# A change to a kernel

A Trainium2 kernel in raw Bass. Each change is traced through the code before it is run; then its result is given, and at the end why.

## The inputs

From the reference program:

~~~python
kernel_name = 'mk_audio_tower_d1_tok_audfeat512_r4_856cc3'
~~~

The reference program's inputs, by name, type and shape:

~~~text
x: float32 [16, 750, 128]
L0_tok_weight1: float32 [2, 128]
L0_attn_gamma: float32 [128]
L0_attn_beta: float32 [128]
L0_attn_wq: float32 [128, 128]
L0_attn_bq: float32 [128]
L0_attn_wk: float32 [128, 128]
L0_attn_bk: float32 [128]
L0_attn_wv: float32 [128, 128]
L0_attn_bv: float32 [128]
L0_attn_wp: float32 [128, 128]
L0_attn_bp: float32 [128]
L0_ffn_gate_w: float32 [128, 16]
L0_ffn_gate_b: float32 [16]
L0_ffn_shared_w1: float32 [128, 192]
L0_ffn_shared_b1: float32 [192]
L0_ffn_shared_w2: float32 [96, 128]
L0_ffn_shared_b2: float32 [128]
L0_ffn_shared_act: float32 [5]
L0_ffn_expert_w1: float32 [16, 128, 192]
L0_ffn_expert_b1: float32 [16, 192]
L0_ffn_expert_w2: float32 [16, 96, 128]
L0_ffn_expert_b2: float32 [16, 128]
L0_ffn_expert_act: float32 [16, 5]
~~~

## The kernel

This version passes the check below. Parts that the changes do not touch are left out, as marked.

~~~python
from contextlib import ExitStack
import concourse.bass as bass
from concourse import mybir
F32 = mybir.dt.float32
I32 = mybir.dt.int32
U32 = mybir.dt.uint32
BF16 = mybir.dt.bfloat16
ALU = mybir.AluOpType
ACT = mybir.ActivationFunctionType
AX = mybir.AxisListType.X
LN_EPS = 1e-5
GN_EPS = 1e-3
GN_GROUPS = 8
TOP_K = 2
class Turn:
    def __init__(self, c, m=None, step=1):
        self.c, self.m, self.step = c, m, step
        self.first = c if m is None else None
        self.n = c if m is None else m * step + c
        self.parity, self.half = self.place(2), self.round(2)
    def place(self, buffers):
        return self.c % buffers
    def round(self, buffers):
        return self.c // buffers if self.m is None else self.m * (self.step // buffers) + self.c // buffers
    def next(self):
        return Turn(self.c + 1, self.m, self.step)
    def reuses(self, buffers):
        return self.first is None or self.first >= buffers
def wait_done(eng, sem, per_turn, n, lag=0):
    value = (n + (1 - lag)) * per_turn
    if not isinstance(value, int) or value > 0:
        eng.wait_ge(sem, value)
def hold(eng, held):
    eng.sem_inc(held, 1)
class Steps:
    def __init__(self, sem, per_turn):
        self.sem, self.per_turn = sem, per_turn
    def begin(self, eng, n):
        self.eng, self.n, self.k = eng, n, 0
    def did(self, ins):
        ins.then_inc(self.sem, 1)
        self.k += 1
        assert self.k <= self.per_turn
    def settle(self):
        self.eng.wait_ge(self.sem, self.n * self.per_turn + self.k)
    def end(self):
        assert self.k == self.per_turn, (self.k, self.per_turn)
def audio_tower(nc, a, out):
    x = a["x"]
    B, ROWS, D = x.shape
    POOL = a["L0_tok_weight1"].shape[0]
    L = ROWS // POOL
    J = 3
    P = L // J
    E = a["L0_ffn_gate_w"].shape[1]
    HID = a["L0_ffn_shared_w2"].shape[0]
    N = B * L
    SCALE = float(D) ** -0.5
    XROW = POOL * D
    GC = D // GN_GROUPS
    assert P * J == L and D == 128 and P <= 128
    TILE = 256
    HALVES = TILE // 128
    NT = (TOP_K * N + E * (TILE - 1)) // TILE
    CAP = N + TILE
    PAD_ROW = E * CAP
    ROW = D + 2
    DEST, WEIGHT = D, D + 1
    SKIP = 1 << 20
    RING = 8
    ZRING = 4
    W2 = 2 * HID
    COLS = W2 + D
    B_G, U_ADD, ALPHA, ALPHA_B, G_LO, G_HI, U_LO, U_HI = range(COLS, COLS + 8)
    WP = COLS + 8
    with ExitStack() as ctx:
        def sb(name, shape, dt=F32):
            return ctx.enter_context(nc.sbuf_tensor(name, shape, dt))
        def sem(name):
            return ctx.enter_context(nc.semaphore(name))
        routed = nc.dram_tensor("routed", [E * CAP + TILE, ROW], F32, kind="Internal").ap()
        slots = nc.dram_tensor("slots", [TOP_K * N, D], F32, kind="Internal").ap()
        bank = [ctx.enter_context(nc.psum_tensor(f"bank{i}", [128, 512], F32)) for i in range(8)]
        ident = sb("ident", [128, 128])
        group_avg = sb("group_avg", [128, 128])
        before = sb("before", [128, 128], BF16)
        ones_bf = sb("ones_bf", [128, 128], BF16)
# ... lines 88 to 91 left out
        eps = sb("eps", [128, 2])
# ... lines 93 to 96 left out
        wq = sb("wq", [128, D])
        wk = sb("wk", [128, D])
# ... lines 99 to 102 left out
        vec = sb("vec", [128, 8])
        GAMMA, BETA, BQ, BK, BV, BQS = range(6)
# ... lines 105 to 114 left out
        nb1 = sb("nb1", [128, 2, J])
        nb2 = sb("nb2", [128, 2, J])
        h0 = sb("h0", [128, 2, J * D])
        st1 = sb("st1", [128, 2, J * 6])
        mv1 = sb("mv1", [128, 2, J * 2])
        rs1 = sb("rs1", [128, 2, 2 * J])
        ln1 = sb("ln1", [128, 2, J * D])
        gst = sb("gst", [128, 2, 8])
        gsm = sb("gsm", [128, 2, 2])
        gco = sb("gco", [128, 2, 12])
        hT = sb("hT", [128, 2, L])
        qT = sb("qT", [128, 2, L])
        kT = sb("kT", [128, 2, L])
        vs = sb("vs", [128, 2, J * D])
        nmax = sb("nmax", [128, 2, J])
        rsum = sb("rsum", [128, 2, J])
        rinv = sb("rinv", [128, 2, J])
        probs = sb("probs", [128, J, L])
        probsT = sb("probsT", [128, J, L])
        res = sb("res", [128, 2, J * D])
        h1 = sb("h1", [128, 2, J * D])
# ... lines 136 to 146 left out
        mask = sb("mask", [128, 2, J * E], BF16)
# ... lines 148 to 151 left out
        H1 = sb("H1", [128, B * J * D])
# ... lines 153 to 174 left out
        s_held_dve = sem("held_dve")
# ... lines 176 to 183 left out
        s_h0 = sem("pooled")
        ln1_stats = Steps(sem("ln1_stats"), 2 * J)
        ln1_rstd = Steps(sem("ln1_rstd"), 2)
        s_ln1 = sem("ln1_applied")
        s_lnT = sem("ln1_transposed")
        gn_stats = Steps(sem("gn_channel_stats"), 3)
        s_group = sem("gn_group_means")
        gn_var = Steps(sem("gn_variance"), 2)
        gn_rstd = Steps(sem("gn_rstd"), 2)
        gn_coef = Steps(sem("gn_coefficients"), 3)
        s_hT = sem("h_ready")
        s_q = sem("q_product")
        s_k = sem("k_product")
        s_v = sem("v_product")
        s_qkv = sem("qkv_in_sbuf")
        s_S = sem("scores")
        s_nmax = sem("row_maxima")
        s_exp = sem("probabilities")
        s_PT = sem("probabilities_transposed")
        s_PTs = sem("transposed_in_sbuf")
        s_O = sem("attention_out")
        s_hback = sem("h_token_major")
        s_res = sem("residual_ready")
        s_rinv = sem("row_sums_inverted")
        s_h1 = sem("h1_ready")
        s_h1kept = [sem(f"h1_kept{q}") for q in range(2)]
# ... lines 210 to 212 left out
        s_resid = sem("pooled_with_out_bias")
        s_nb1 = sem("ln1_offsets")
# ... lines 215 to 221 left out
        topw = Steps(sem("top_weights_and_mask"), 5)
        s_rank = sem("ranks")
# ... lines 224 to 255 left out
        def cols(t, b):
            return t[:, b.parity, :]
        psF, psG = bank[0], bank[0][:, 384:386]
        psQ, psK, psV = bank[1], bank[4], bank[3]
        psO = bank[3]
        psS = [bank[4], bank[5], bank[1]]
        psPT = [bank[6], bank[7]]
        psH = bank[5]
        psX = bank[2]
        psR = bank[2][:, 0:J * E]
        psTot = bank[2][:, J * E:(J + 1) * E]
# ... lines 267 to 269 left out
        N_CONST = 20
        N_PARAMS = 13
        N_EXPW = 10
        SETUP_ATTENTION = 5
        SETUP_ABS = 7
        TABLE_COLUMNS = 23
        CL = 2 * (E + 1)
        shared_pack = pack[:, E * WP:(E + 1) * WP]
        def w1_of(w, two):
            return w[:, 0:W2].rearrange("d (i two) -> d two i", two=2)[:, two, :]
# ... lines 280 to 283 left out
        def attention_iterations(eng, body):
            lo, hi = 3, B - 5
            assert (hi - lo) % 2 == 0
            def edge(i):
                body(*(Turn(n) if 0 <= n < B else None for n in (i + 3, i + 2, i + 1, i, i - 1, i - 2)))
            for i in range(-3, lo):
                edge(i)
            with eng.Fori(0, (hi - lo) // 2) as m:
                for i in (lo, lo + 1):
                    body(*(Turn(n, m, 2) for n in (i + 3, i + 2, i + 1, i, i - 1, i - 2)))
            for i in range(hi, B + 2):
                edge(i)
# ... lines 296 to 298 left out
            def edge(u):
                sh = Turn(u // 4) if u // 4 < B else None
                before_ = Turn(u // 4 - 1) if u % 4 == 0 and u > 0 and u // 4 <= B else None
                body(*(Turn(n) if 0 <= n < NT else None for n in (u, u - 1, u - 2, u - 3)), u % 4, sh, before_)
# ... lines 303 to 310 left out
        def batches(eng, body):
            for n in range(ZRING):
                body(Turn(n))
            with eng.Fori(0, (B - ZRING) // ZRING) as m:
                for n in range(ZRING, 2 * ZRING):
                    body(Turn(n, m, ZRING))
        def write_pads(eng, first):
            eng.wait_ge(s_ends, 1)
            for e in range(first, E, 2):
                r = eng.value_load(ends[0:1, e:e + 1], min_val=0, max_val=E * CAP - TILE)
                eng.dma_start(routed[bass.ds(r, TILE), :].rearrange("(p h) c -> p (h c)", h=HALVES), pads[:]).then_inc(s_pad, 16)
        def setup_dve_done(eng):
            eng.wait_ge(setup_dve.sem, setup_dve.per_turn)
# ... lines 324 to 334 left out
            def load_x(b):
                wait_done(sp, s_mul, 1, b.n, 2)
                sp.dma_start(xin[0:P, b.parity, :], x[bass.ds(b.n, 1)].rearrange("o (p r) d -> p (o r d)", p=P)).then_inc(s_x[b.parity], 16)
            def keep(a, b, c, d, k, r):
                if a:
                    if a.first == 0:
                        load_x(a)
                    if a.first != B - 1:
                        load_x(a.next())
                if k:
                    wait_done(sp, s_x2t, 1, k.n)
                    sp.dma_start(X2T[:, bass.ds(k.n * L, L)], cols(x2t, k)).then_inc(s_x2kept[k.parity], 16)
                if d:
                    wait_done(sp, s_h1, J, d.n)
                    sp.dma_start(H1[0:P, bass.ds(d.n * (J * D), J * D)], h1[0:P, d.parity, :]).then_inc(s_h1kept[d.parity], 16)
# ... lines 350 to 357 left out
            def load_tile(x, h, g, y, part, sh, shp):
                if x:
                    q = x.place(RING)
                    if x.reuses(RING):
                        sp.wait_ge(s_back[q], x.round(RING) * (16 * HALVES))
                    r = sp.value_load(where[0:1, bass.ds(x.n, 1)], min_val=0, max_val=PAD_ROW)
                    sp.dma_start(xs[:, q, :], routed[bass.ds(r, TILE), :].rearrange("(p h) c -> p (h c)", h=HALVES)).then_inc(s_xs[q], 16)
                    w = sp.value_load(where[0:1, bass.ds(x.n + 128, 1)], min_val=0, max_val=(E - 1) * WP)
                    sp.dma_start(wt[:, q, :], pack[:, bass.ds(w, WP)]).then_inc(s_xs[q], 16)
# ... lines 367 to 369 left out
            def load_slots(b):
                wait_done(sp, s_zz, 1, b.n, ZRING)
                q = b.place(ZRING)
                sp.dma_start(z[0:P, q], slots.rearrange("(s n) d -> n s d", s=TOP_K)[bass.ds(b.n * L, L)]
                             .rearrange("(p j) s d -> p s j d", p=P)).then_inc(s_z[q], 16)
            batches(sp, load_slots)
        @block.gpsimd
        def _(pool):
# ... lines 378 to 408 left out
            def rows_out(a, b, c, d, k, r):
# ... lines 410 to 434 left out
                if a:
                    wait_done(pool, s_h0, 1, a.n)
                    hold(pool, s_held_pool)
                    pool.tensor_tensor(H1[0:P, bass.ds(a.n * (J * D), J * D)].rearrange("p (j d) -> p j d", j=J), h0[0:P, a.parity, :].rearrange("p (j d) -> p j d", j=J),
                                       out_bias[0:P, :].unsqueeze(1).broadcast_to([P, J, D]), ALU.add).then_inc(s_resid, 1)
            attention_iterations(pool, rows_out)
            def scatter_tile(x, h, g, y, part, sh, shp):
                if y:
                    q = y.place(RING)
                    wait_done(pool, s_ys, HALVES, y.n)
                    hold(pool, s_held_pool)
                    for h in range(HALVES):
                        pool.indirect_dma_start(out=slots[:, :], out_offset=bass.IndirectOffsetOnAxis(ap=xs[:, q, h * ROW + DEST:h * ROW + DEST + 1].bitcast(I32), axis=0),
                                                in_=ys[:, q, h * D:(h + 1) * D], in_offset=None,
                                                bounds_check=TOP_K * N - 1, oob_is_err=False).then_inc(s_back[q], 16)
            tile_iterations(pool, scatter_tile)
            def add_slots(b):
                q = b.place(ZRING)
                pool.wait_ge(s_z[q], (b.round(ZRING) + 1) * 16)
                wait_done(pool, s_fin, 1, b.n, 2)
                pool.tensor_tensor(zz[0:P, b.parity, :], z[0:P, q, 0], z[0:P, q, 1], ALU.add).then_inc(s_zz, 1)
            batches(pool, add_slots)
        @block.tensor
        def _(pe):
            pe.wait_ge(s_const, N_CONST)
            pe.wait_ge(s_params, 16 * N_PARAMS)
            pe.transpose(bank[0][:, 0:D], wv[:], ident[:]).then_inc(s_setup_pe, 1)
            pe.wait_ge(setup_dve.sem, 2)
            pe.matmul(bank[1][:, 0:D], wvT[:], wp[:], start=True, stop=True)
            pe.matmul(bank[1][:, D:2 * D], bv_cols[:], wp[:], start=True, stop=True).then_inc(s_setup_pe, 1)
            pe.wait_ge(setup_dve.sem, SETUP_ATTENTION)
            def body(a, b, c, d, k, r):
                if r:
                    wait_done(pe, topw.sem, topw.per_turn, r.n)
                    mk = mask[0:P, r.parity, :]
                    for j in range(J):
# ... lines 471 to 473 left out
                    for j in range(J):
                        last = pe.matmul(psTot[:, :], ones_bf[0:P, :], mk[:, j * E:(j + 1) * E], start=(j == 0), stop=(j == J - 1))
                    last.then_inc(s_rank, 1)
                if d:
                    def transpose_probs(j):
                        pe.wait_ge(s_exp, d.n * J + (j + 1))
                        if j == 2:
                            pe.wait_ge(s_PTs, d.n * J + 1)
                        elif d.reuses(1):
                            pe.wait_ge(s_PTs, d.n * J - j)
                        for i in range(J):
                            last = pe.transpose(psPT[j % 2][0:P, i * P:(i + 1) * P], probs[0:P, j, i * P:(i + 1) * P], ident[0:P, 0:P])
                        last.then_inc(s_PT, 1)
                    def attend(j):
                        wait_done(pe, s_PTs, 1, d.n * J + j)
                        if j == 0:
                            wait_done(pe, s_qkv, 3, *((c.n,) if c else (d.n,)))
                        for i in range(J):
                            last = pe.matmul(psO[0:P, j * D:(j + 1) * D], probsT[0:P, j, i * P:(i + 1) * P], vs[0:P, d.parity, i * D:(i + 1) * D],
                                             start=(i == 0), stop=(i == J - 1))
                        last.then_inc(s_O, 1)
                    transpose_probs(0)
                    transpose_probs(1)
                    wait_done(pe, s_exp, J, d.n)
                    for j in range(J):
                        last = pe.transpose(psH[0:P, j * D:(j + 1) * D], hT[:, d.parity, j * P:(j + 1) * P], ident[:])
                    last.then_inc(s_hback, 1)
                if c:
                    wait_done(pe, s_hT, 1, c.n)
                    wait_done(pe, s_exp, J, c.n, 1)
                    pe.matmul(psQ[:, 0:L], wq[:], cols(hT, c), start=True, stop=True).then_inc(s_q, 1)
                    pe.matmul(psK[:, 0:L], wk[:], cols(hT, c), start=True, stop=True).then_inc(s_k, 1)
                if d:
                    transpose_probs(2)
                if c:
                    wait_done(pe, s_h1, J, c.n, 2)
                    for j in range(J):
                        last = pe.matmul(psV[0:P, j * D:(j + 1) * D], hT[:, c.parity, j * P:(j + 1) * P], wvp[:], start=True, stop=True)
                    last.then_inc(s_v, 1)
                if b:
                    wait_done(pe, s_ln1, J, b.n)
                    wait_done(pe, s_hT, 1, b.n, 1)
                    for j in range(J):
                        last = pe.transpose(psF[:, j * P:(j + 1) * P], ln1[0:P, b.parity, j * D:(j + 1) * D], ident[0:P, 0:P])
                    last.then_inc(s_lnT, 1)
                if k:
                    wait_done(pe, s_ln2, J, k.n)
                    if k.reuses(1):
                        pe.wait_ge(place.sem, (k.n - 1) * place.per_turn + 2)
                    for j in range(J):
                        last = pe.transpose(psX[:, j * P:(j + 1) * P], xrow[0:P, k.parity, j * TOP_K * ROW:j * TOP_K * ROW + D], ident[0:P, 0:P])
                    last.then_inc(s_x2T, 1)
                if d:
                    attend(0)
                    attend(1)
                if b:
                    wait_done(pe, gn_stats.sem, gn_stats.per_turn, b.n)
                    pe.matmul(psG, group_avg[:], gst[:, b.parity, 6:8], start=True, stop=True).then_inc(s_group, 1)
                if d:
                    attend(2)
                if k:
                    wait_done(pe, s_x2t, 1, k.n)
                    for j in range(J):
                        last = pe.matmul(psL[0:P, j * E:(j + 1) * E], x2t[:, k.parity, j * P:(j + 1) * P], gate_w[:], start=True, stop=True)
                    last.then_inc(s_gate, 1)
                if c:
                    wait_done(pe, s_qkv, 3, c.n)
                    wait_done(pe, s_res, 1, c.n, 1)
                    for j in range(J):
                        pe.matmul(psS[j][0:P, 0:L], qT[:, c.parity, j * P:(j + 1) * P], cols(kT, c), start=True, stop=True).then_inc(s_S, 1)
            attention_iterations(pe, body)
            pe.wait_ge(s_expw, 16 * N_EXPW)
            wait_done(pe, place.sem, place.per_turn, B - 1)
            b1v = b1[:].rearrange("e (i two) -> e two i", two=2)
            for two in range(2):
                last = pe.transpose(bank[2][0:HID, two * 32:two * 32 + E + 1], b1v[:, two, :], ident[0:E + 1, 0:E + 1])
            last.then_inc(s_setup_pe, 1)
            pe.wait_ge(table.sem, TABLE_COLUMNS)
            pe.matmul(where_row, tab[:, 0:1], ident[:], start=True, stop=True)
            pe.matmul(where_exp, tab[:, 1:2], ident[:], start=True, stop=True).then_inc(s_row, 1)
            for q in range(2):
                pe.wait_ge(s_x2kept[q], 16 * (B // 2))
            setup_dve_done(pe)
            wait_done(pe, table.sem, table.per_turn, 0)
            def tile(x, h, g, y, part, sh, shp):
                if h:
# ... lines 560 to 562 left out
                    for two in range(2):
                        last = pe.matmul(psHid[h.parity][0:HID, two * TILE:(two + 1) * TILE], w1_of(wt[:, q, :], two), xt[:, h.parity, :], start=True, stop=True)
                    last.then_inc(s_hid, 1)
                if x:
                    q = x.place(RING)
                    pe.wait_ge(s_xs[q], (x.round(RING) + 1) * 32)
                    wait_done(pe, s_xt, 1, x.n, 2)
                    for k in range(HALVES):
                        last = pe.transpose(psXT[x.parity][:, k * 128:(k + 1) * 128], xs[:, q, k * ROW:k * ROW + D], ident[:])
                    last.then_inc(s_xT, 1)
                if y:
                    q = y.place(RING)
# ... lines 575 to 594 left out
        def _(act):
# ... lines 596 to 609 left out
            act.wait_ge(setup_dve.sem, SETUP_ATTENTION)
            def rstd(steps, b, out_ln, out_rstd, var, scale, eps_col):
                steps.begin(act, b.n)
                steps.did(act.activation(out_ln, var, ACT.Ln, scale=scale, bias=eps_col))
                steps.settle()
                steps.did(act.activation(out_rstd, out_ln, ACT.Exp, scale=-0.5))
                steps.end()
            def ln_apply(b, dst, copies, stride, src, nb, rs, done):
                for j in range(J):
                    o = dst[0:P, b.parity, j * copies * stride:(j + 1) * copies * stride].rearrange("p (s c) -> p s c", s=copies)[:, :, 0:D]
                    i = src[0:P, b.parity, j * D:(j + 1) * D].unsqueeze(1).broadcast_to([P, copies, D])
                    act.activation(o, i, ACT.Identity, scale=rs[0:P, b.parity, J + j:J + j + 1], bias=nb[0:P, b.parity, j:j + 1]).then_inc(done, 1)
            def body(a, b, c, d, k, r):
                def copy_probs(j):
                    wait_done(act, s_PT, 1, d.n * J + j)
                    if d.reuses(1):
                        act.wait_ge(s_O, (d.n - 1) * J + (j + 1))
                    act.activation(probsT[0:P, j, :], psPT[j % 2][0:P, 0:L], ACT.Copy).then_inc(s_PTs, 1)
                if d:
                    copy_probs(0)
                    copy_probs(1)
                if k:
                    wait_done(act, s_nb2, 1, k.n)
                    if k.reuses(2):
                        act.wait_ge(s_scat[k.parity], k.half * (16 * J * TOP_K))
                    ln_apply(k, xrow, TOP_K, ROW, h1, nb2, rs2, s_ln2)
                if c:
                    wait_done(act, s_q, 1, c.n)
                    act.activation(cols(qT, c), psQ[:, 0:L], ACT.Identity, scale=SCALE, bias=vec[:, BQS:BQS + 1]).then_inc(s_qkv, 1)
                    wait_done(act, s_k, 1, c.n)
                    act.activation(cols(kT, c), psK[:, 0:L], ACT.Identity, bias=vec[:, BK:BK + 1]).then_inc(s_qkv, 1)
                if d:
                    copy_probs(2)
                if c:
                    wait_done(act, s_v, 1, c.n)
                    act.activation(vs[0:P, c.parity, :], psV[0:P, 0:J * D], ACT.Copy).then_inc(s_qkv, 1)
                if k:
                    wait_done(act, s_x2T, 1, k.n)
                    if k.reuses(2):
                        act.wait_ge(s_x2kept[k.parity], k.half * 16)
                    act.activation(cols(x2t, k), psX[:, 0:L], ACT.Copy).then_inc(s_x2t, 1)
                if a:
                    wait_done(act, ln1_stats.sem, ln1_stats.per_turn, a.n)
                    rs = rs1[0:P, a.parity, :]
                    rstd(ln1_rstd, a, rs[:, 0:J], rs[:, J:2 * J], mv1[0:P, a.parity, :].rearrange("p (j s) -> p s j", s=2)[:, 1, :], 1.0, eps[0:P, 0:1])
                if b:
                    wait_done(act, gn_var.sem, gn_var.per_turn, b.n)
                    g = gco[:, b.parity, :]
                    rstd(gn_rstd, b, g[:, 1:2], g[:, 2:3], g[:, 0:1], -1.0, eps[:, 1:2])
                if a:
                    wait_done(act, s_nb1, 1, a.n)
                    ln_apply(a, ln1, 1, D, h0, nb1, rs1, s_ln1)
                if b:
                    wait_done(act, gn_coef.sem, gn_coef.per_turn, b.n)
                    act.activation(cols(hT, b), psF[:, 0:L], ACT.Identity, scale=g[:, 3:4], bias=g[:, 5:6]).then_inc(s_hT, 1)
                if d:
                    wait_done(act, ln2_stats.sem, ln2_stats.per_turn, d.n)
                    rs = rs2[0:P, d.parity, :]
                    rstd(ln2_rstd, d, rs[:, 0:J], rs[:, J:2 * J], mv2[0:P, d.parity, :].rearrange("p (j s) -> p s j", s=2)[:, 1, :], 1.0, eps[0:P, 0:1])
                if k:
                    wait_done(act, topk.sem, topk.per_turn, k.n)
                    act.activation(gap[0:P, k.parity, J:2 * J], gap[0:P, k.parity, 0:J], ACT.Exp).then_inc(s_gap, 1)
                if c:
                    for j in range(J):
                        wait_done(act, s_nmax, 1, c.n * J + j)
                        if c.reuses(1):
                            act.wait_ge(s_PT, (c.n - 1) * J + (j + 1))
                        act.activation(probs[0:P, j, :], psS[j][0:P, 0:L], ACT.Exp, bias=nmax[0:P, c.parity, j:j + 1],
                                       accum_out=rsum[0:P, c.parity, j:j + 1]).then_inc(s_exp, 1)
            attention_iterations(act, body)
            write_pads(act, 1)
            act.wait_ge(setup_dve.sem, SETUP_ABS)
            act.activation(soft[:, 2 * CL:3 * CL], soft[:, CL:2 * CL], ACT.Exp).then_inc(s_soft, 1)
            act.wait_ge(s_soft, 1)
            act.activation(soft[:, 3 * CL:4 * CL], soft[:, 2 * CL:3 * CL], ACT.Ln, bias=1.0).then_inc(s_soft, 1)
            act.preload_act_table_set("sigmoid_and_others")
            setup_dve_done(act)
            def tile(x, h, g, y, part, sh, shp):
                if x:
                    wait_done(act, s_xT, 1, x.n)
                    wait_done(act, s_hid, 1, x.n, 2)
                    act.activation(xt[:, x.parity, :], psXT[x.parity][:, 0:TILE], ACT.Copy).then_inc(s_xt, 1)
                if y:
                    q = y.place(RING)
# ... lines 694 to 696 left out
                    for k in range(HALVES):
                        act.activation(ys[:, q, k * D:(k + 1) * D], psY[y.parity][:, k * D:(k + 1) * D], ACT.Copy,
                                       scale=xs[:, q, k * ROW + WEIGHT:k * ROW + WEIGHT + 1]).then_inc(s_ys, 1)
                if h:
                    w = wt[:, h.place(RING), :]
# ... lines 702 to 711 left out
            def store(b):
                wait_done(act, s_fin, 1, b.n)
                act.dma_start(out[bass.ds(b.n, 1)].rearrange("o (p j) d -> p (o j d)", p=P), fin[0:P, b.parity, :]).then_inc(s_out[b.parity], 16)
# ... lines 715 to 718 left out
        def _(dve):
# ... lines 720 to 732 left out
            assert setup.k == SETUP_ATTENTION
            def ln_stats(steps, b, src, st, mv):
                steps.begin(dve, b.n)
                for j in range(J):
                    steps.did(dve.bn_stats(st[0:P, b.parity, j * 6:(j + 1) * 6], src[0:P, b.parity, j * D:(j + 1) * D]))
                steps.settle()
                hold(dve, s_held_dve)
                for j in range(J):
                    steps.did(dve.bn_aggr(mv[0:P, b.parity, j * 2:(j + 1) * 2], st[0:P, b.parity, j * 6:(j + 1) * 6]))
                steps.end()
            def offsets(b, nb, mv, rs, done):
                dve.scalar_tensor_tensor(nb[0:P, b.parity, :], mv[0:P, b.parity, :].rearrange("p (j s) -> p s j", s=2)[:, 0, :], -1.0,
                                         rs[0:P, b.parity, J:2 * J], ALU.mult, ALU.mult).then_inc(done, 1)
            def body(a, b, c, d, k, r):
                if k:
                    wait_done(dve, ln2_rstd.sem, ln2_rstd.per_turn, k.n)
                    offsets(k, nb2, mv2, rs2, s_nb2)
                if a:
                    dve.wait_ge(s_x[a.parity], (a.half + 1) * 16)
                    wait_done(dve, s_h0, 1, a.n, 2)
                    dve.tensor_tensor(xm[0:P, a.parity, :].rearrange("p (j c) -> p j c", j=J), xin[0:P, a.parity, :].rearrange("p (j c) -> p j c", j=J),
                                      wpool[0:P, :].unsqueeze(1).broadcast_to([P, J, XROW]), ALU.mult).then_inc(s_mul, 1)
                if r:
                    wait_done(dve, s_rank, 1, r.n)
                    place.begin(dve, r.n)
                    hr = hot[0:P, r.parity, :]
# ... lines 759 to 766 left out
                    place.settle()
                    place.did(dve.tensor_copy(pos[0:P, r.parity, :], posf[0:P, :]))
                    place.end()
                if d:
                    wait_done(dve, s_hback, 1, d.n)
                    wait_done(dve, s_resid, 1, d.n)
                    dve.tensor_tensor(res[0:P, d.parity, :], psH[0:P, 0:J * D], H1[0:P, bass.ds(d.n * (J * D), J * D)], ALU.add).then_inc(s_res, 1)
                if a:
                    wait_done(dve, s_h0, 1, a.n)
                    ln_stats(ln1_stats, a, h0, st1, mv1)
                if b:
                    g, gm, gc = gst[:, b.parity, :], gsm[:, b.parity, :], gco[:, b.parity, :]
                    wait_done(dve, s_lnT, 1, b.n)
                    gn_stats.begin(dve, b.n)
                    gn_stats.did(dve.bn_stats(g[:, 0:6], psF[:, 0:L]))
                    gn_stats.settle()
                    hold(dve, s_held_dve)
                    gn_stats.did(dve.bn_aggr(g[:, 6:8], g[:, 0:6]))
                    gn_stats.settle()
                    gn_stats.did(dve.scalar_tensor_tensor(g[:, 7:8], g[:, 6:7], g[:, 6:7], g[:, 7:8], ALU.mult, ALU.add))
                    gn_stats.end()
                if a:
                    wait_done(dve, ln1_rstd.sem, ln1_rstd.per_turn, a.n)
                    offsets(a, nb1, mv1, rs1, s_nb1)
                if d:
                    wait_done(dve, s_exp, J, d.n)
                    dve.reciprocal(rinv[0:P, d.parity, :], rsum[0:P, d.parity, :]).then_inc(s_rinv, 1)
                if b:
                    wait_done(dve, s_group, 1, b.n)
                    gn_var.begin(dve, b.n)
                    gn_var.did(dve.tensor_copy(gm, psG))
                    gn_var.settle()
                    gn_var.did(dve.scalar_tensor_tensor(gc[:, 0:1], gm[:, 0:1], gm[:, 0:1], gm[:, 1:2], ALU.mult, ALU.subtract))
                    gn_var.end()
                if d:
                    wait_done(dve, s_rinv, 1, d.n)
                    if d.reuses(2):
                        dve.wait_ge(s_h1kept[d.parity], d.half * 16)
                    wait_done(dve, s_O, J, d.n)
                    for j in range(J):
                        dve.scalar_tensor_tensor(h1[0:P, d.parity, j * D:(j + 1) * D], psO[0:P, j * D:(j + 1) * D], rinv[0:P, d.parity, j:j + 1],
                                                 res[0:P, d.parity, j * D:(j + 1) * D], ALU.mult, ALU.add).then_inc(s_h1, 1)
                if b:
                    wait_done(dve, gn_rstd.sem, gn_rstd.per_turn, b.n)
                    gn_coef.begin(dve, b.n)
                    gn_coef.did(dve.tensor_tensor(gc[:, 3:4], gc[:, 2:3], vec[:, GAMMA:GAMMA + 1], ALU.mult))
                    gn_coef.settle()
                    gn_coef.did(dve.tensor_tensor(gc[:, 4:5], gm[:, 0:1], gc[:, 3:4], ALU.mult))
                    gn_coef.settle()
                    gn_coef.did(dve.tensor_tensor(gc[:, 5:6], vec[:, BETA:BETA + 1], gc[:, 4:5], ALU.subtract))
                    gn_coef.end()
                if d:
                    wait_done(dve, s_h1, J, d.n)
                    ln_stats(ln2_stats, d, h1, st2, mv2)
                if k:
# ... lines 822 to 839 left out
                if c:
                    for j in range(J):
                        wait_done(dve, s_S, 1, c.n * J + j)
                        dve.tensor_reduce(nmax[0:P, c.parity, j:j + 1], psS[j][0:P, 0:L], AX, ALU.max, negate=True).then_inc(s_nmax, 1)
                if k:
                    topk.settle()
# ... lines 846 to 863 left out
            def T(i):
                return tab[:, i * E:(i + 1) * E]
            def step(ins):
                table.did(ins)
                table.settle()
# ... lines 869 to 899 left out
            def sp(i):
                return soft[:, i * CL:(i + 1) * CL].rearrange("p (f e) -> p f e", f=2)
# ... lines 902 to 926 left out
                def clip(two, t, lo, hi, done):
                    w = wt[:, h.place(RING), :]
                    wait_done(dve, s_hid, 1, h.n)
                    wait_done(dve, s_act, 1, h.n, 2)
                    dve.tensor_scalar(t[0:HID, h.parity, :], psHid[h.parity][0:HID, two * TILE:(two + 1) * TILE], w[0:HID, lo:lo + 1], w[0:HID, hi:hi + 1],
                                      ALU.max, ALU.min).then_inc(done, 1)
# ... lines 933 to 967 left out
            def result(b):
                wait_done(dve, s_zz, 1, b.n)
                if b.reuses(2):
                    dve.wait_ge(s_out[b.parity], b.half * 16)
                dve.tensor_tensor(fin[0:P, b.parity, :], zz[0:P, b.parity, :], H1[0:P, bass.ds(b.n * (J * D), J * D)], ALU.add).then_inc(s_fin, 1)
            batches(dve, result)
    return nc
_INS = ['x', 'L0_tok_weight1', 'L0_attn_gamma', 'L0_attn_beta', 'L0_attn_wq', 'L0_attn_bq', 'L0_attn_wk', 'L0_attn_bk', 'L0_attn_wv', 'L0_attn_bv',
        'L0_attn_wp', 'L0_attn_bp', 'L0_ffn_gate_w', 'L0_ffn_gate_b', 'L0_ffn_shared_w1', 'L0_ffn_shared_b1', 'L0_ffn_shared_w2', 'L0_ffn_shared_b2',
        'L0_ffn_shared_act', 'L0_ffn_expert_w1', 'L0_ffn_expert_b1', 'L0_ffn_expert_w2', 'L0_ffn_expert_b2', 'L0_ffn_expert_act']
def kernel(**inputs):
# ... lines 979 to 984 left out
    for name in _INS:
        v = _np.ascontiguousarray(inputs[name])
        arrays[f"in_{name}"] = v
        args[name] = nc.dram_tensor(f"in_{name}", v.shape, _mybir.dt.from_np(v.dtype), kind="ExternalInput").ap()
    b, rows, d = arrays["in_x"].shape
    out = nc.dram_tensor("out", (b, rows // 2, d), _mybir.dt.float32, kind="ExternalOutput").ap()
# ... lines 991 to 994 left out
~~~

## The check

Each version is built for the chip and then run in the instruction-level simulator with its race detector on. The run must end, and the outputs must be finite and agree with the reference within bounds. A version can fail by a data race, a semaphore race, a deadlock, NaN or inf, wrong values, a read of memory that it has not written, or a refusal by the build. The simulator fills memory that was never written with NaN and refuses most reads of bytes that still belong to an earlier tile.

## Change 1, to the kernel above

~~~diff
--- before.py
+++ after.py
@@ -464,48 +464,25 @@
             pe.matmul(bank[1][:, D:2 * D], bv_cols[:], wp[:], start=True, stop=True).then_inc(s_setup_pe, 1)
             pe.wait_ge(setup_dve.sem, SETUP_ATTENTION)
             def body(a, b, c, d, k, r):
-                if r:
-                    wait_done(pe, topw.sem, topw.per_turn, r.n)
-                    mk = mask[0:P, r.parity, :]
-                    for j in range(J):
-                        for i in range(j):
-                            pe.matmul(psR[0:P, j * E:(j + 1) * E], ones_bf[0:P, 0:P], mk[:, i * E:(i + 1) * E], start=(i == 0), stop=False)
-                        pe.matmul(psR[0:P, j * E:(j + 1) * E], before[0:P, 0:P], mk[:, j * E:(j + 1) * E], start=(j == 0), stop=True)
-                    for j in range(J):
-                        last = pe.matmul(psTot[:, :], ones_bf[0:P, :], mk[:, j * E:(j + 1) * E], start=(j == 0), stop=(j == J - 1))
-                    last.then_inc(s_rank, 1)
-                if d:
-                    def transpose_probs(j):
-                        pe.wait_ge(s_exp, d.n * J + (j + 1))
-                        if j == 2:
-                            pe.wait_ge(s_PTs, d.n * J + 1)
-                        elif d.reuses(1):
-                            pe.wait_ge(s_PTs, d.n * J - j)
-                        for i in range(J):
-                            last = pe.transpose(psPT[j % 2][0:P, i * P:(i + 1) * P], probs[0:P, j, i * P:(i + 1) * P], ident[0:P, 0:P])
-                        last.then_inc(s_PT, 1)
-                    def attend(j):
-                        wait_done(pe, s_PTs, 1, d.n * J + j)
-                        if j == 0:
-                            wait_done(pe, s_qkv, 3, *((c.n,) if c else (d.n,)))
-                        for i in range(J):
-                            last = pe.matmul(psO[0:P, j * D:(j + 1) * D], probsT[0:P, j, i * P:(i + 1) * P], vs[0:P, d.parity, i * D:(i + 1) * D],
-                                             start=(i == 0), stop=(i == J - 1))
-                        last.then_inc(s_O, 1)
-                    transpose_probs(0)
-                    transpose_probs(1)
-                    wait_done(pe, s_exp, J, d.n)
-                    for j in range(J):
-                        last = pe.transpose(psH[0:P, j * D:(j + 1) * D], hT[:, d.parity, j * P:(j + 1) * P], ident[:])
-                    last.then_inc(s_hback, 1)
+                def transpose_probs(j):
+                    pe.wait_ge(s_exp, d.n * J + (j + 1))
+                    if j == 2:
+                        pe.wait_ge(s_PTs, d.n * J + 1)
+                    elif d.reuses(1):
+                        pe.wait_ge(s_PTs, d.n * J - j)
+                    for i in range(J):
+                        last = pe.transpose(psPT[j % 2][0:P, i * P:(i + 1) * P], probs[0:P, j, i * P:(i + 1) * P], ident[0:P, 0:P])
+                    last.then_inc(s_PT, 1)
+                def attend(j):
+                    wait_done(pe, s_PTs, 1, d.n * J + j)
+                    if j == 0:
+                        pe.wait_ge(s_qkv, c.n * 3 + 1 if c else (d.n + 1) * 3)
+                    for i in range(J):
+                        last = pe.matmul(psO[0:P, j * D:(j + 1) * D], probsT[0:P, j, i * P:(i + 1) * P], vs[0:P, d.parity, i * D:(i + 1) * D],
+                                         start=(i == 0), stop=(i == J - 1))
+                    last.then_inc(s_O, 1)
                 if c:
                     wait_done(pe, s_hT, 1, c.n)
-                    wait_done(pe, s_exp, J, c.n, 1)
-                    pe.matmul(psQ[:, 0:L], wq[:], cols(hT, c), start=True, stop=True).then_inc(s_q, 1)
-                    pe.matmul(psK[:, 0:L], wk[:], cols(hT, c), start=True, stop=True).then_inc(s_k, 1)
-                if d:
-                    transpose_probs(2)
-                if c:
                     wait_done(pe, s_h1, J, c.n, 2)
                     for j in range(J):
                         last = pe.matmul(psV[0:P, j * D:(j + 1) * D], hT[:, c.parity, j * P:(j + 1) * P], wvp[:], start=True, stop=True)
@@ -516,6 +493,39 @@
                     for j in range(J):
                         last = pe.transpose(psF[:, j * P:(j + 1) * P], ln1[0:P, b.parity, j * D:(j + 1) * D], ident[0:P, 0:P])
                     last.then_inc(s_lnT, 1)
+                if d:
+                    transpose_probs(0)
+                if c:
+                    if c.reuses(1):
+                        pe.wait_ge(s_exp, (c.n - 1) * J + 1)
+                    pe.matmul(psK[:, 0:L], wk[:], cols(hT, c), start=True, stop=True).then_inc(s_k, 1)
+                if d:
+                    transpose_probs(1)
+                if d:
+                    for j in range(J):
+                        last = pe.transpose(psH[0:P, j * D:(j + 1) * D], hT[:, d.parity, j * P:(j + 1) * P], ident[:])
+                    last.then_inc(s_hback, 1)
+                if d:
+                    transpose_probs(2)
+                if c:
+                    wait_done(pe, s_exp, J, c.n, 1)
+                    pe.matmul(psQ[:, 0:L], wq[:], cols(hT, c), start=True, stop=True).then_inc(s_q, 1)
+                if r:
+                    wait_done(pe, topw.sem, topw.per_turn, r.n)
+                    mk = mask[0:P, r.parity, :]
+                    for j in range(J):
+                        for i in range(j):
+                            pe.matmul(psR[0:P, j * E:(j + 1) * E], ones_bf[0:P, 0:P], mk[:, i * E:(i + 1) * E], start=(i == 0), stop=False)
+                        pe.matmul(psR[0:P, j * E:(j + 1) * E], before[0:P, 0:P], mk[:, j * E:(j + 1) * E], start=(j == 0), stop=True)
+                    for j in range(J):
+                        last = pe.matmul(psTot[:, :], ones_bf[0:P, :], mk[:, j * E:(j + 1) * E], start=(j == 0), stop=(j == J - 1))
+                    last.then_inc(s_rank, 1)
+                if b:
+                    wait_done(pe, gn_stats.sem, gn_stats.per_turn, b.n)
+                    pe.matmul(psG, group_avg[:], gst[:, b.parity, 6:8], start=True, stop=True).then_inc(s_group, 1)
+                if d:
+                    for j in range(J):
+                        attend(j)
                 if k:
                     wait_done(pe, s_ln2, J, k.n)
                     if k.reuses(1):
@@ -523,24 +533,20 @@
                     for j in range(J):
                         last = pe.transpose(psX[:, j * P:(j + 1) * P], xrow[0:P, k.parity, j * TOP_K * ROW:j * TOP_K * ROW + D], ident[0:P, 0:P])
                     last.then_inc(s_x2T, 1)
-                if d:
-                    attend(0)
-                    attend(1)
-                if b:
-                    wait_done(pe, gn_stats.sem, gn_stats.per_turn, b.n)
-                    pe.matmul(psG, group_avg[:], gst[:, b.parity, 6:8], start=True, stop=True).then_inc(s_group, 1)
-                if d:
-                    attend(2)
+                def scores(j):
+                    pe.matmul(psS[j][0:P, 0:L], qT[:, c.parity, j * P:(j + 1) * P], cols(kT, c), start=True, stop=True).then_inc(s_S, 1)
+                if c:
+                    wait_done(pe, s_qkv, 3, c.n)
+                    wait_done(pe, s_res, 1, c.n, 1)
+                    scores(0)
                 if k:
                     wait_done(pe, s_x2t, 1, k.n)
                     for j in range(J):
                         last = pe.matmul(psL[0:P, j * E:(j + 1) * E], x2t[:, k.parity, j * P:(j + 1) * P], gate_w[:], start=True, stop=True)
                     last.then_inc(s_gate, 1)
                 if c:
-                    wait_done(pe, s_qkv, 3, c.n)
-                    wait_done(pe, s_res, 1, c.n, 1)
-                    for j in range(J):
-                        pe.matmul(psS[j][0:P, 0:L], qT[:, c.parity, j * P:(j + 1) * P], cols(kT, c), start=True, stop=True).then_inc(s_S, 1)
+                    scores(1)
+                    scores(2)
             attention_iterations(pe, body)
             pe.wait_ge(s_expw, 16 * N_EXPW)
             wait_done(pe, place.sem, place.per_turn, B - 1)
@@ -627,41 +633,43 @@
                     act.activation(probsT[0:P, j, :], psPT[j % 2][0:P, 0:L], ACT.Copy).then_inc(s_PTs, 1)
                 if d:
                     copy_probs(0)
+                if c:
+                    wait_done(act, s_v, 1, c.n)
+                    act.activation(vs[0:P, c.parity, :], psV[0:P, 0:J * D], ACT.Copy).then_inc(s_qkv, 1)
+                if d:
                     copy_probs(1)
+                if c:
+                    wait_done(act, s_k, 1, c.n)
+                    act.activation(cols(kT, c), psK[:, 0:L], ACT.Identity, bias=vec[:, BK:BK + 1]).then_inc(s_qkv, 1)
+                if d:
+                    copy_probs(2)
+                if c:
+                    wait_done(act, s_q, 1, c.n)
+                    act.activation(cols(qT, c), psQ[:, 0:L], ACT.Identity, scale=SCALE, bias=vec[:, BQS:BQS + 1]).then_inc(s_qkv, 1)
+                if b:
+                    wait_done(act, gn_var.sem, gn_var.per_turn, b.n)
+                    g = gco[:, b.parity, :]
+                    rstd(gn_rstd, b, g[:, 1:2], g[:, 2:3], g[:, 0:1], -1.0, eps[:, 1:2])
                 if k:
                     wait_done(act, s_nb2, 1, k.n)
                     if k.reuses(2):
                         act.wait_ge(s_scat[k.parity], k.half * (16 * J * TOP_K))
                     ln_apply(k, xrow, TOP_K, ROW, h1, nb2, rs2, s_ln2)
-                if c:
-                    wait_done(act, s_q, 1, c.n)
-                    act.activation(cols(qT, c), psQ[:, 0:L], ACT.Identity, scale=SCALE, bias=vec[:, BQS:BQS + 1]).then_inc(s_qkv, 1)
-                    wait_done(act, s_k, 1, c.n)
-                    act.activation(cols(kT, c), psK[:, 0:L], ACT.Identity, bias=vec[:, BK:BK + 1]).then_inc(s_qkv, 1)
-                if d:
-                    copy_probs(2)
-                if c:
-                    wait_done(act, s_v, 1, c.n)
-                    act.activation(vs[0:P, c.parity, :], psV[0:P, 0:J * D], ACT.Copy).then_inc(s_qkv, 1)
+                if b:
+                    wait_done(act, gn_coef.sem, gn_coef.per_turn, b.n)
+                    act.activation(cols(hT, b), psF[:, 0:L], ACT.Identity, scale=g[:, 3:4], bias=g[:, 5:6]).then_inc(s_hT, 1)
+                if a:
+                    wait_done(act, ln1_stats.sem, ln1_stats.per_turn, a.n)
+                    rs = rs1[0:P, a.parity, :]
+                    rstd(ln1_rstd, a, rs[:, 0:J], rs[:, J:2 * J], mv1[0:P, a.parity, :].rearrange("p (j s) -> p s j", s=2)[:, 1, :], 1.0, eps[0:P, 0:1])
                 if k:
                     wait_done(act, s_x2T, 1, k.n)
                     if k.reuses(2):
                         act.wait_ge(s_x2kept[k.parity], k.half * 16)
                     act.activation(cols(x2t, k), psX[:, 0:L], ACT.Copy).then_inc(s_x2t, 1)
                 if a:
-                    wait_done(act, ln1_stats.sem, ln1_stats.per_turn, a.n)
-                    rs = rs1[0:P, a.parity, :]
-                    rstd(ln1_rstd, a, rs[:, 0:J], rs[:, J:2 * J], mv1[0:P, a.parity, :].rearrange("p (j s) -> p s j", s=2)[:, 1, :], 1.0, eps[0:P, 0:1])
-                if b:
-                    wait_done(act, gn_var.sem, gn_var.per_turn, b.n)
-                    g = gco[:, b.parity, :]
-                    rstd(gn_rstd, b, g[:, 1:2], g[:, 2:3], g[:, 0:1], -1.0, eps[:, 1:2])
-                if a:
                     wait_done(act, s_nb1, 1, a.n)
                     ln_apply(a, ln1, 1, D, h0, nb1, rs1, s_ln1)
-                if b:
-                    wait_done(act, gn_coef.sem, gn_coef.per_turn, b.n)
-                    act.activation(cols(hT, b), psF[:, 0:L], ACT.Identity, scale=g[:, 3:4], bias=g[:, 5:6]).then_inc(s_hT, 1)
                 if d:
                     wait_done(act, ln2_stats.sem, ln2_stats.per_turn, d.n)
                     rs = rs2[0:P, d.parity, :]
@@ -747,11 +755,32 @@
                 if k:
                     wait_done(dve, ln2_rstd.sem, ln2_rstd.per_turn, k.n)
                     offsets(k, nb2, mv2, rs2, s_nb2)
+                if b:
+                    g, gm, gc = gst[:, b.parity, :], gsm[:, b.parity, :], gco[:, b.parity, :]
+                    wait_done(dve, s_lnT, 1, b.n)
+                    gn_stats.begin(dve, b.n)
+                    gn_stats.did(dve.bn_stats(g[:, 0:6], psF[:, 0:L]))
+                    gn_stats.settle()
+                    hold(dve, s_held_dve)
+                    gn_stats.did(dve.bn_aggr(g[:, 6:8], g[:, 0:6]))
+                    gn_stats.settle()
+                    gn_stats.did(dve.scalar_tensor_tensor(g[:, 7:8], g[:, 6:7], g[:, 6:7], g[:, 7:8], ALU.mult, ALU.add))
+                    gn_stats.end()
                 if a:
                     dve.wait_ge(s_x[a.parity], (a.half + 1) * 16)
                     wait_done(dve, s_h0, 1, a.n, 2)
                     dve.tensor_tensor(xm[0:P, a.parity, :].rearrange("p (j c) -> p j c", j=J), xin[0:P, a.parity, :].rearrange("p (j c) -> p j c", j=J),
                                       wpool[0:P, :].unsqueeze(1).broadcast_to([P, J, XROW]), ALU.mult).then_inc(s_mul, 1)
+                if d:
+                    wait_done(dve, s_exp, J, d.n)
+                    dve.reciprocal(rinv[0:P, d.parity, :], rsum[0:P, d.parity, :]).then_inc(s_rinv, 1)
+                if d:
+                    wait_done(dve, s_hback, 1, d.n)
+                    wait_done(dve, s_resid, 1, d.n)
+                    dve.tensor_tensor(res[0:P, d.parity, :], psH[0:P, 0:J * D], H1[0:P, bass.ds(d.n * (J * D), J * D)], ALU.add).then_inc(s_res, 1)
+                if a:
+                    wait_done(dve, s_h0, 1, a.n)
+                    ln_stats(ln1_stats, a, h0, st1, mv1)
                 if r:
                     wait_done(dve, s_rank, 1, r.n)
                     place.begin(dve, r.n)
@@ -767,30 +796,6 @@
                     place.settle()
                     place.did(dve.tensor_copy(pos[0:P, r.parity, :], posf[0:P, :]))
                     place.end()
-                if d:
-                    wait_done(dve, s_hback, 1, d.n)
-                    wait_done(dve, s_resid, 1, d.n)
-                    dve.tensor_tensor(res[0:P, d.parity, :], psH[0:P, 0:J * D], H1[0:P, bass.ds(d.n * (J * D), J * D)], ALU.add).then_inc(s_res, 1)
-                if a:
-                    wait_done(dve, s_h0, 1, a.n)
-                    ln_stats(ln1_stats, a, h0, st1, mv1)
-                if b:
-                    g, gm, gc = gst[:, b.parity, :], gsm[:, b.parity, :], gco[:, b.parity, :]
-                    wait_done(dve, s_lnT, 1, b.n)
-                    gn_stats.begin(dve, b.n)
-                    gn_stats.did(dve.bn_stats(g[:, 0:6], psF[:, 0:L]))
-                    gn_stats.settle()
-                    hold(dve, s_held_dve)
-                    gn_stats.did(dve.bn_aggr(g[:, 6:8], g[:, 0:6]))
-                    gn_stats.settle()
-                    gn_stats.did(dve.scalar_tensor_tensor(g[:, 7:8], g[:, 6:7], g[:, 6:7], g[:, 7:8], ALU.mult, ALU.add))
-                    gn_stats.end()
-                if a:
-                    wait_done(dve, ln1_rstd.sem, ln1_rstd.per_turn, a.n)
-                    offsets(a, nb1, mv1, rs1, s_nb1)
-                if d:
-                    wait_done(dve, s_exp, J, d.n)
-                    dve.reciprocal(rinv[0:P, d.parity, :], rsum[0:P, d.parity, :]).then_inc(s_rinv, 1)
                 if b:
                     wait_done(dve, s_group, 1, b.n)
                     gn_var.begin(dve, b.n)
@@ -798,14 +803,9 @@
                     gn_var.settle()
                     gn_var.did(dve.scalar_tensor_tensor(gc[:, 0:1], gm[:, 0:1], gm[:, 0:1], gm[:, 1:2], ALU.mult, ALU.subtract))
                     gn_var.end()
-                if d:
-                    wait_done(dve, s_rinv, 1, d.n)
-                    if d.reuses(2):
-                        dve.wait_ge(s_h1kept[d.parity], d.half * 16)
-                    wait_done(dve, s_O, J, d.n)
-                    for j in range(J):
-                        dve.scalar_tensor_tensor(h1[0:P, d.parity, j * D:(j + 1) * D], psO[0:P, j * D:(j + 1) * D], rinv[0:P, d.parity, j:j + 1],
-                                                 res[0:P, d.parity, j * D:(j + 1) * D], ALU.mult, ALU.add).then_inc(s_h1, 1)
+                if a:
+                    wait_done(dve, ln1_rstd.sem, ln1_rstd.per_turn, a.n)
+                    offsets(a, nb1, mv1, rs1, s_nb1)
                 if b:
                     wait_done(dve, gn_rstd.sem, gn_rstd.per_turn, b.n)
                     gn_coef.begin(dve, b.n)
@@ -815,6 +815,14 @@
                     gn_coef.settle()
                     gn_coef.did(dve.tensor_tensor(gc[:, 5:6], vec[:, BETA:BETA + 1], gc[:, 4:5], ALU.subtract))
                     gn_coef.end()
+                if d:
+                    wait_done(dve, s_rinv, 1, d.n)
+                    if d.reuses(2):
+                        dve.wait_ge(s_h1kept[d.parity], d.half * 16)
+                    wait_done(dve, s_O, J, d.n)
+                    for j in range(J):
+                        dve.scalar_tensor_tensor(h1[0:P, d.parity, j * D:(j + 1) * D], psO[0:P, j * D:(j + 1) * D], rinv[0:P, d.parity, j:j + 1],
+                                                 res[0:P, d.parity, j * D:(j + 1) * D], ALU.mult, ALU.add).then_inc(s_h1, 1)
                 if d:
                     wait_done(dve, s_h1, J, d.n)
                     ln_stats(ln2_stats, d, h1, st2, mv2)
~~~

### Trace

1. Hunks, in diff order.
 - PE, first hunk: `r` ranks (bank 2), probability transposes (banks 6/7), psH (bank 5), Q (bank 1) and K (bank 4) leave the head. psV (bank 3) now comes first. `attend` now waits `s_qkv` at `c.n * 3 + 1` instead of `(c.n+1)*3`.
 - PE, second: after psF, the order is PT0, K, PT1, psH, PT2, Q, ranks, psG, `attend` 0-2. The full `s_exp` wait before psH goes, and K gets the wait `(c.n - 1) * J + 1`.
 - PE, third: psX, then scores(0), gate, scores(1), scores(2).
 - ACT: copy_probs(0), vs, copy_probs(1), kT, copy_probs(2), qT, gn rstd, ln2 apply, hT, ln1 rstd, x2t, ln1 apply.
 - DVE, first: after nb2, gn_stats, pooling multiply, rinv, res, ln1_stats, then place.
 - DVE, second: the old positions of those blocks are removed.
 - DVE, third: h1 leaves its place after gn_var; nb1 (`ln1_rstd` wait) takes that place.
 - DVE, fourth: h1 goes after gn_coef.
 No tensor, shape or semaphore is added.

2. PE head, bank 3. Does psV overwrite psO too early? `wait_done(pe, s_h1, J, c.n, 2)` gives (c.n-1)*3. For c=5, d=4 that is 12, so turns 0 to 3 have been read out of psO. PE then writes psV(5). `attend(0)` of d=4 next needs psV(5) copied: ACT now issues vs first among the three `s_qkv` increments, so value 5*3+1=16 means vs(5) is done. With c absent, d=B-1 waits 3B, the total. The new threshold matches the new ACT order.

3. Banks 4, 5 and 1. K writes bank 4, which held psS[0] of d. Its wait `(c.n - 1) * J + 1` is d*3+1: the first exp of d has read bank 4, and that exp followed the DVE maximum through `s_nmax`. psH writes bank 5, psS[1]; the full wait is gone, but `transpose_probs(1)` just before waits `s_exp` at d*3+2, which covers exp 1. Q writes bank 1, psS[2], behind `wait_done(pe, s_exp, J, c.n, 1)`, i.e. c*3. All three are closed. Scores reuse these banks after `s_qkv` full (K and Q copied) and `s_res` (psH read).

4. Banks 6/7 and probsT. PT0 waits `s_PTs` at d*3, PT1 at d*3-1, PT2 at d*3+1; the last proves copy_probs(0) finished with bank 6. ACT issues copy 0, vs, copy 1, kT, copy 2, and PE produces V, PT0, K, PT1, PT2, Q. ACT's first wait is PT0, which PE issues after V and psF; psF waits `s_ln1` b and `s_hT` c, both from the previous trip. No circle arises here.

5. hT reuse: psH reads `hT[:, d.parity]`, and ACT writes `cols(hT, b)` with b=d+2, the same slot. Does the write follow the read? The hT write waits gn_coef, behind gn_rstd, gn_var and `s_group`. PE issues the psG matmul after psH, and the Trainium skill's TensorE page says matmuls complete in program order. Closed.

6. Bank 2: ranks of r follow the previous trip's gate, which waited `s_x2t`, so psX was read. psX of k waits place step 2 of r. DVE place needs `s_rank`, which PE issues before psX. The location of psL is in lines left out, so its bank cannot be judged.

7. Now the waits between ACT and DVE, since both lists were reordered separately. ACT's sequence in the middle is:
 - gn rstd, after `wait_done(act, gn_var.sem, ...)` for b;
 - ln2 apply for k;
 - `wait_done(act, gn_coef.sem, gn_coef.per_turn, b.n)`, then the hT write;
 - `wait_done(act, ln1_stats.sem, ...)`, then `rstd(ln1_rstd, a, ...)`.
 DVE's sequence is:
 - gn_stats b, ln1_stats a, place r, gn_var b;
 - `wait_done(dve, ln1_rstd.sem, ln1_rstd.per_turn, a.n)`, then `offsets(a, nb1, ...)`;
 - `wait_done(dve, gn_rstd.sem, ...)`, then gn_coef b.
 Question: can DVE reach gn_coef b before ACT reaches ln1 rstd a?

8. Run the first trips. At i=-3 the turns are a=0 and b=-1, hence None. ACT waits ln1_stats=6 and raises `ln1_rstd` to 2; DVE waits for (0+1)*2=2, issues nb1, ACT applies ln1. This trip ends.
 At i=-2 the turns are a=1, b=0; c, d, k and r are None. PE psF(0) gets `s_ln1`=3 and raises `s_lnT`. DVE runs gn_stats(0) to 3 and ln1_stats(1) to 12. PE raises `s_group` to 1. DVE gn_var(0) reaches 2. ACT passes that wait and raises gn_rstd to 2.
 ACT then waits gn_coef >= (0+1)*3 = 3, whose value is 0. DVE waits ln1_rstd >= (1+1)*2 = 4, whose value is 2.

9. Does any other line raise either semaphore? `ln1_rstd` is incremented only through `steps.did` in ACT's `rstd` call for a, which stands behind the gn_coef wait. `gn_coef` is incremented only by the three `gn_coef.did` calls on DVE, behind the ln1_rstd wait. Each engine's stream executes its semaphore waits in program order, so neither side can pass. The reordering that could have freed it is absent: the old ACT body did `rstd(ln1_rstd, ...)` before the gn_coef wait, and the old DVE body did nb1 before gn_var; only half of that relation remains. The circle is closed on every schedule.

10. Earlier failures? Up to that point only pooling, ln1, psF, gn_stats, psG and gn_var have run. psF is read by bn_stats after `s_lnT`, and psG is written after gn_stats, so bank 0 is ordered. `g` is assigned in ACT's first `if b:` before its later use, `gc` likewise on DVE. The pooling body in `rows_out` is partly left out, but the diff does not touch it.

11. Remaining place: h1 moved after gn_coef waits `s_O`, `s_rinv` and `s_h1kept` as before; rinv's `s_exp` wait travels with it. No second fault appears among these lines.

12. Forecast: the bank handovers hold, yet the run should stop in the second attention trip. ACT waits for gn_coef of turn 0 while DVE waits for ln1_rstd of turn 1, each held behind the other's wait. This is certain and precedes anything else suspected.

Verdict before the run: it deadlocks (chance of passing: 2 in 100).

### Result

The version deadlocked.

~~~text
DeadlockException: Deadlock detected!
simulate(): machine quiescent with 34 timeline(s) still parked — deadlock:
  core 0 I-1537: parked on SemWait { wait: SyncWait { sync_type: semaphore, id: 122, ant_name: Some("h_ready"), wait_mode: sem_ge_imm, wait_value: Some(1), wait_reg: None }, receive_overhead_ns: 29 }
  core 0 I-2598: parked on SemWait { wait: SyncWait { sync_type: semaphore, id: 121, ant_name: Some("gn_coefficients"), wait_mode: sem_ge_imm, wait_value: Some(3), wait_reg: None }, receive_overhead_ns: 8 }
[cut]
~~~

## Trying a fix

Step 9 already found it. `gn_coefficients` at 3 is the ACT wait for turn 0; `h_ready` at 1 follows from it. The DVE line is not shown: the message is cut. The repair must put `gn_coef` ahead of the `ln1_rstd` wait; moving nb1 keeps ACT's new order.

~~~diff
--- before.py
+++ after.py
@@ -804,7 +804,4 @@
                     gn_var.did(dve.scalar_tensor_tensor(gc[:, 0:1], gm[:, 0:1], gm[:, 0:1], gm[:, 1:2], ALU.mult, ALU.subtract))
                     gn_var.end()
-                if a:
-                    wait_done(dve, ln1_rstd.sem, ln1_rstd.per_turn, a.n)
-                    offsets(a, nb1, mv1, rs1, s_nb1)
                 if b:
                     wait_done(dve, gn_rstd.sem, gn_rstd.per_turn, b.n)
@@ -816,4 +813,7 @@
                     gn_coef.did(dve.tensor_tensor(gc[:, 5:6], vec[:, BETA:BETA + 1], gc[:, 4:5], ALU.subtract))
                     gn_coef.end()
+                if a:
+                    wait_done(dve, ln1_rstd.sem, ln1_rstd.per_turn, a.n)
+                    offsets(a, nb1, mv1, rs1, s_nb1)
                 if d:
                     wait_done(dve, s_rinv, 1, d.n)
~~~

DVE now raises `gn_coef` after a wait on `gn_rstd` only, which ACT raises before its hT wait; ACT then reaches `ln1_rstd` and DVE issues nb1. No count changes. The remaining risk lies in later trips that the deadlock hid: ln1_stats now precedes place, so a left-out Pool order could close another circle, and the bank of `psL` is not printed. The printed handovers hold, so a pass is more likely than not. Chance of passing: 77 in 100.

The patched version passed the check.

The pass confirms that nb1 behind gn_coef opens the circle, and it shows no circle through the left-out Pool order named as a risk; it proves nothing for a chip, where the patched version was not run. "a wait on `gn_rstd` only" is too narrow: `gn_coef.settle()` waits too. The patch cures the fault, giving up nb1's place ahead of gn_coef. By the code, ACT's ln1 rstd ahead of its hT block would serve too, so "The repair must put `gn_coef` ahead of the `ln1_rstd` wait" is too strict.

## Why change 1 failed

An engine's stream must not wait for an increment whose producer stands behind a wait on something that this stream issues later. The rule comes from the code, with the Trainium skill's overview: each engine has its own stream and synchronises only through semaphores. Before the change, ACT's ln1 rstd came ahead of its gn_coef wait, which protected these lines. Both waits are in the program itself, so a chip would hang too (not run).

The trace in hindsight. Steps 7 to 9 decided it, and the circle they draw holds: they set the two engines' orders side by side and ran the first two trips by hand. Step 9's "only half of that relation remains" is loose: the change reverses both orders named there, and what remains is nb1 ahead of gn_coef on DVE. Step 10's "only" list leaves out the `rstd(gn_rstd, b, ...)` that step 8 had already run on ACT, which changes nothing in its conclusion. Recounted values agree: 12 for `s_h1`, 16 for `s_qkv`, 12 for ln1_stats at a=1.

Step 6 left the bank of psL open because its definition is left out, and step 10 noted that `rows_out` is partly left out. The patched version moves only nb1 on DVE and keeps every other part of change 1, so the handovers of steps 2 to 6 and the moved h1 of step 11 raise no objection in the simulator; its pass settles nothing about a chip.

To carry over. When blocks are reordered on two engines that exchange semaphores in both directions, list each engine's waits and increments in its new order and run the first trip in which two turns overlap.
